# Start-up of a fused cross-attention and MoE block: setup transposes and copies interleaved with the first pair iteration on TensorE and ScalarE

A Trainium2 kernel in raw Bass, reviewed for correctness before it was run.

## The reference

~~~python
import numpy as np
import jax
import jax.numpy as jnp
def _softmax(x, axis=-1):
    return jax.nn.softmax(x, axis=axis)
def _gelu(x):
    return jax.nn.gelu(x, approximate=True)
def _silu(x):
    return jax.nn.silu(x)
def _sigmoid(x):
    return jax.nn.sigmoid(x)
def _layernorm(x, axis=-1, eps=1e-05):
    m = jnp.mean(x, axis=axis, keepdims=True)
    v = jnp.var(x, axis=axis, keepdims=True)
    return (x - m) / jnp.sqrt(v + eps)
def _scatter_add(tgt, idx, src, axis=0):
    return tgt.at[idx].add(src)
def _segment_sum(src, seg, n):
    return jax.ops.segment_sum(src, seg, n)
kernel_name = 'mk_xattn_ffn_d1_seqx_r4_57a114'
def setup_inputs(seed: int=0):
    np.random.seed(seed)
    _w = jnp.asarray
    def _rec_inputs():
        import jax
        import jax.numpy as jnp
        _rk = jax.random.key(seed)
        x = -0.000125 + 0.9999 * jax.random.normal(jax.random.fold_in(_rk, 1), (2, 1024, 256), jnp.float32)
        _lenS = 1024 - jax.random.randint(jax.random.fold_in(_rk, 7), (2,), 0, max(1, 1024 // 4) + 1, jnp.int32)
        _lenS2 = 77 - jax.random.randint(jax.random.fold_in(_rk, 8), (2,), 0, max(1, 77 // 4) + 1, jnp.int32)
        _ctx_1024P = jax.random.normal(jax.random.fold_in(_rk, 11), (2, 16, 256), jnp.float32)
        _ctx_1024c = jax.random.dirichlet(jax.random.fold_in(_rk, 511), 0.3 * jnp.ones((16,), jnp.float32), (2, 77))
        _ctx_1024t = jnp.einsum('bsk,bkd->bsd', _ctx_1024c, _ctx_1024P)
        _ctx_1024t = _ctx_1024t * jax.lax.rsqrt(jnp.mean(jnp.square(_ctx_1024t)) + 1e-12) * 0.953939
        ctx_1024 = -1.52775e-05 + 0.999936 * (_ctx_1024t + 0.3 * jax.random.normal(jax.random.fold_in(_rk, 611), (2, 77, 256), jnp.float32))
        _validS = jnp.arange(1024)[None, :] < _lenS[:, None]
        _validS2 = jnp.arange(77)[None, :] < _lenS2[:, None]
        _causal = jnp.tril(jnp.ones((1024, 1024), dtype=bool))
        mask_BxS2_if1 = jnp.where(jnp.ones((2, 77), dtype=bool), 1, 0).astype(jnp.int32)
        return (x, ctx_1024, mask_BxS2_if1)
    x, ctx_1024, mask_BxS2_if1 = _rec_inputs()
    def _L0_xattn_setup():
        import jax, jax.numpy as jnp
        import numpy as np
        NEG = -10000.0
        key = jax.random.key(seed)
        k1, k2, k3 = jax.random.split(key, 3)
        B, L, D, H = (16, 512, 256, 256)
        x1 = jax.random.normal(k1, (B, L, D), dtype=jnp.float32)
        x2 = jax.random.normal(k2, (B, L, D), dtype=jnp.float32)
        x2_mask = jnp.ones((B, L), dtype=jnp.int64)
        W = jax.random.normal(k3, (H, D), dtype=jnp.float32) * (1.0 / np.sqrt(D))
        diagonal = jnp.ones((H,), dtype=jnp.float32)
        return {'x1': x1, 'x2': x2, 'x2_mask': x2_mask, 'W': W, 'diagonal': diagonal}
    _L0_xattn_all = _L0_xattn_setup()
    _L0_xattn_in = {k: v for k, v in _L0_xattn_all.items() if k in ('W', 'diagonal')}
    del _L0_xattn_all
    def _L0_ffn_setup():
        import jax, jax.numpy as jnp
        import numpy as np
        D = 256
        H = 4
        HD = D // H
        E = 8
        FF = 1024
        CAP_FACTOR = 1.0
        def _ln(x, g, b, eps=1e-05):
            mu = jnp.mean(x, -1, keepdims=True)
            v = jnp.mean((x - mu) ** 2, -1, keepdims=True)
            return (x - mu) * jax.lax.rsqrt(v + eps) * g + b
        def _mha(x, w, b, ow, ob):
            L, N, _ = x.shape
            qkv = x @ w.T + b
            q, k, v = jnp.split(qkv, 3, axis=-1)
            rh = lambda t: t.reshape(L, N, H, HD).transpose(1, 2, 0, 3)
            q, k, v = (rh(q), rh(k), rh(v))
            scores = jnp.einsum('nhld,nhmd->nhlm', q, k) / np.float32(np.sqrt(HD))
            attn = jax.nn.softmax(scores, axis=-1)
            o = jnp.einsum('nhlm,nhmd->nhld', attn, v).transpose(2, 0, 1, 3).reshape(L, N, D)
            return o @ ow.T + ob
        def _moe(x, wg, w1, b1, w2, b2):
            L, N, _ = x.shape
            S = L * N
            cap = int(CAP_FACTOR * S) // E
            xf = x.reshape(S, D)
            gates = jax.nn.softmax(xf @ wg, axis=-1)
            idx = jnp.argmax(gates, axis=-1)
            mask1 = jax.nn.one_hot(idx, E, dtype=x.dtype)
            loc = jnp.sum((jnp.cumsum(mask1, 0) - 1.0) * mask1, -1).astype(jnp.int32)
            keep = loc < cap
            gate_val = jnp.take_along_axis(gates, idx[:, None], -1)[:, 0]
            slot = jnp.where(keep, idx.astype(jnp.int32) * cap + loc, E * cap)
            disp = jnp.zeros((E * cap, D), x.dtype).at[slot].set(xf, mode='drop')
            disp = disp.reshape(E, cap, D)
            h = jnp.einsum('ecd,edf->ecf', disp, w1) + b1[:, None, :]
            y = (jnp.einsum('ecf,efd->ecd', h, w2) + b2[:, None, :]).reshape(E * cap, D)
            out = jnp.where(keep[:, None], gate_val[:, None] * y[jnp.minimum(slot, E * cap - 1)], 0.0)
            return out.reshape(L, N, D)
        key = jax.random.key(seed)
        ks = jax.random.split(key, 8)
        L, N = (256, 16)
        s = 0.02
        return {'x': jax.random.normal(ks[0], (L, N, D), jnp.float32), 'in_proj_w': jax.random.normal(ks[1], (3 * D, D), jnp.float32) * s, 'in_proj_b': jnp.zeros((3 * D,), jnp.float32), 'out_proj_w': jax.random.normal(ks[2], (D, D), jnp.float32) * s, 'out_proj_b': jnp.zeros((D,), jnp.float32), 'ln1_g': jnp.ones((D,), jnp.float32), 'ln1_b': jnp.zeros((D,), jnp.float32), 'ln2_g': jnp.ones((D,), jnp.float32), 'ln2_b': jnp.zeros((D,), jnp.float32), 'wg': jax.random.normal(ks[3], (D, E), jnp.float32) * s, 'w1': jax.random.normal(ks[4], (E, D, FF), jnp.float32) * s, 'b1': jnp.zeros((E, FF), jnp.float32), 'w2': jax.random.normal(ks[5], (E, FF, D), jnp.float32) * s, 'b2': jnp.zeros((E, D), jnp.float32)}
    _L0_ffn_all = _L0_ffn_setup()
    _L0_ffn_in = {k: v for k, v in _L0_ffn_all.items() if k in ('in_proj_w', 'in_proj_b', 'out_proj_w', 'out_proj_b', 'ln1_g', 'ln1_b', 'ln2_g', 'ln2_b', 'wg', 'w1', 'b1', 'w2', 'b2')}
    del _L0_ffn_all
    return {'x': x, 'ctx_1024': ctx_1024, 'mask_BxS2_if1': mask_BxS2_if1, 'L0_xattn_W': _L0_xattn_in['W'], 'L0_xattn_diagonal': _L0_xattn_in['diagonal'], 'L0_ffn_in_proj_w': _L0_ffn_in['in_proj_w'], 'L0_ffn_in_proj_b': _L0_ffn_in['in_proj_b'], 'L0_ffn_out_proj_w': _L0_ffn_in['out_proj_w'], 'L0_ffn_out_proj_b': _L0_ffn_in['out_proj_b'], 'L0_ffn_ln1_g': _L0_ffn_in['ln1_g'], 'L0_ffn_ln1_b': _L0_ffn_in['ln1_b'], 'L0_ffn_ln2_g': _L0_ffn_in['ln2_g'], 'L0_ffn_ln2_b': _L0_ffn_in['ln2_b'], 'L0_ffn_wg': _L0_ffn_in['wg'], 'L0_ffn_w1': _L0_ffn_in['w1'], 'L0_ffn_b1': _L0_ffn_in['b1'], 'L0_ffn_w2': _L0_ffn_in['w2'], 'L0_ffn_b2': _L0_ffn_in['b2']}
def reference(x, ctx_1024, mask_BxS2_if1, L0_xattn_W, L0_xattn_diagonal, L0_ffn_in_proj_w, L0_ffn_in_proj_b, L0_ffn_out_proj_w, L0_ffn_out_proj_b, L0_ffn_ln1_g, L0_ffn_ln1_b, L0_ffn_ln2_g, L0_ffn_ln2_b, L0_ffn_wg, L0_ffn_w1, L0_ffn_b1, L0_ffn_w2, L0_ffn_b2):
    import jax
    import jax.numpy as jnp
    def _L0_xattn_ref(x1, x2, x2_mask, W, diagonal):
        import jax, jax.numpy as jnp
        import numpy as np
        NEG = -10000.0
        x1_rep = jax.nn.relu(jnp.einsum('bld,hd->blh', x1, W))
        x2_rep = jax.nn.relu(jnp.einsum('bld,hd->blh', x2, W))
        scores = jnp.einsum('bih,bjh->bij', x1_rep * diagonal, x2_rep)
        m = (1.0 - x2_mask.astype(scores.dtype)) * NEG
        alpha = jax.nn.softmax(scores + m[:, None, :], axis=-1)
        return jnp.einsum('bij,bjd->bid', alpha, x2)
    def _L0_ffn_ref(x, in_proj_w, in_proj_b, out_proj_w, out_proj_b, ln1_g, ln1_b, ln2_g, ln2_b, wg, w1, b1, w2, b2):
        import jax, jax.numpy as jnp
        import numpy as np
        D = 256
        H = 4
        HD = D // H
        E = 8
        FF = 1024
        CAP_FACTOR = 1.0
        def _ln(x, g, b, eps=1e-05):
            mu = jnp.mean(x, -1, keepdims=True)
            v = jnp.mean((x - mu) ** 2, -1, keepdims=True)
            return (x - mu) * jax.lax.rsqrt(v + eps) * g + b
        def _mha(x, w, b, ow, ob):
            L, N, _ = x.shape
            qkv = x @ w.T + b
            q, k, v = jnp.split(qkv, 3, axis=-1)
            rh = lambda t: t.reshape(L, N, H, HD).transpose(1, 2, 0, 3)
            q, k, v = (rh(q), rh(k), rh(v))
            scores = jnp.einsum('nhld,nhmd->nhlm', q, k) / np.float32(np.sqrt(HD))
            attn = jax.nn.softmax(scores, axis=-1)
            o = jnp.einsum('nhlm,nhmd->nhld', attn, v).transpose(2, 0, 1, 3).reshape(L, N, D)
            return o @ ow.T + ob
        def _moe(x, wg, w1, b1, w2, b2):
            L, N, _ = x.shape
            S = L * N
            cap = int(CAP_FACTOR * S) // E
            xf = x.reshape(S, D)
            gates = jax.nn.softmax(xf @ wg, axis=-1)
            idx = jnp.argmax(gates, axis=-1)
            mask1 = jax.nn.one_hot(idx, E, dtype=x.dtype)
            loc = jnp.sum((jnp.cumsum(mask1, 0) - 1.0) * mask1, -1).astype(jnp.int32)
            keep = loc < cap
            gate_val = jnp.take_along_axis(gates, idx[:, None], -1)[:, 0]
            slot = jnp.where(keep, idx.astype(jnp.int32) * cap + loc, E * cap)
            disp = jnp.zeros((E * cap, D), x.dtype).at[slot].set(xf, mode='drop')
            disp = disp.reshape(E, cap, D)
            h = jnp.einsum('ecd,edf->ecf', disp, w1) + b1[:, None, :]
            y = (jnp.einsum('ecf,efd->ecd', h, w2) + b2[:, None, :]).reshape(E * cap, D)
            out = jnp.where(keep[:, None], gate_val[:, None] * y[jnp.minimum(slot, E * cap - 1)], 0.0)
            return out.reshape(L, N, D)
        y1 = _ln(x + _mha(x, in_proj_w, in_proj_b, out_proj_w, out_proj_b), ln1_g, ln1_b)
        y2 = _ln(y1 + _moe(y1, wg, w1, b1, w2, b2), ln2_g, ln2_b)
        return y2
    x = x + _L0_xattn_ref(_layernorm(x, axis=-1), ctx_1024, mask_BxS2_if1, L0_xattn_W, L0_xattn_diagonal)
    x = x + _L0_ffn_ref(_layernorm(x, axis=-1), L0_ffn_in_proj_w, L0_ffn_in_proj_b, L0_ffn_out_proj_w, L0_ffn_out_proj_b, L0_ffn_ln1_g, L0_ffn_ln1_b, L0_ffn_ln2_g, L0_ffn_ln2_b, L0_ffn_wg, L0_ffn_w1, L0_ffn_b1, L0_ffn_w2, L0_ffn_b2)
    return x
_drawn_inputs = setup_inputs
def setup_inputs(seed=0):
    import zlib
    import numpy as np
    out = dict(_drawn_inputs(seed))
    spreads = {'L0_xattn_diagonal': (1.0, 0.2),
     'L0_ffn_in_proj_b': (0.0, 0.665),
     'L0_ffn_out_proj_b': (0.0, 0.1),
     'L0_ffn_ln1_g': (1.0, 0.2),
     'L0_ffn_ln1_b': (0.0, 0.1),
     'L0_ffn_ln2_g': (1.0, 0.2),
     'L0_ffn_ln2_b': (0.0, 0.1),
     'L0_ffn_b1': (0.0, 0.8),
     'L0_ffn_b2': (0.0, 0.8)}
    factors = {'L0_ffn_wg': 4.087, 'L0_ffn_w1': 4.37, 'L0_ffn_w2': 4.094}
    for name, (base, spread) in spreads.items():
        noise = np.random.default_rng([zlib.crc32(name.encode()), seed]).standard_normal(out[name].shape)
        drawn = base * np.exp(spread * noise) if base else spread * noise
        out[name] = jnp.asarray(drawn.astype(out[name].dtype))
    for name, factor in factors.items():
        out[name] = (out[name] * factor).astype(out[name].dtype)
    return out
~~~

## The kernel before

This version passed the check below.

Parts that the change does not touch are left out, as marked.

~~~python
from contextlib import ExitStack
import concourse.bass as bass
from concourse import mybir
ALU = mybir.AluOpType
ACT = mybir.ActivationFunctionType
AX = mybir.AxisListType
F32 = mybir.dt.float32
BF16 = mybir.dt.bfloat16
I32 = mybir.dt.int32
P = 128
EPS = 1e-5
NEG = -10000.0
K, V, Q = 0, 1, 2
def block_kernel(nc, x, ctx_in, mask, w_x, diag, w_in, b_in, w_out, b_out, g1, be1, g2, be2,
                 wg, w1, b1, w2, b2, out, xdisp):
    L, N, D = x.shape
    S2 = ctx_in.shape[1]
    E, _, FF = w1.shape
    NJ = N // P
    T = L * NJ
    DC = D // P
    FT = FF // P
    H = 4
    HD = D // H
    CAP = L * N // E
    PW = L * D
    DW = 2 * D + 2
    GATE, TOK = 2 * D, 2 * D + 1
    NTOK = 2 * L * N
    EARLY = NJ - 2
    assert L == 2 and NJ == E and DC == 2 and FT == 8 and NJ % 2 == 0 and CAP == 2 * P
    with ExitStack() as ctx:
        def sb(name, shape, dt=F32):
            return ctx.enter_context(nc.sbuf_tensor(name, shape, dt))
        def sem(name):
            return ctx.enter_context(nc.semaphore(name))
        def bank(name):
            return ctx.enter_context(nc.psum_tensor(name, [P, 512], F32))
# ... lines 39 to 113 left out
        WW = 2 * DC * FF
# ... lines 115 to 133 left out
        TA, TB, WA, WB, AC, BQ, BV, BK = [bank(n) for n in
# ... lines 135 to 174 left out
        def pair(t, j):
            return t[:, bass.ds(j * PW, PW)].rearrange("p (l d) -> p l d", l=L)
        def both(t):
            return t.rearrange("p (l d) -> p l d", l=L)
        @block.sync
        def _(sp):
# ... lines 181 to 184 left out
            for l in range(L):
                sp.dma_start(x_v[:, l, 1:2, :], x_t[:, l, 1:2, :]).then_inc(s_xl1, 16)
            sp.dma_start(win_raw[:, :, :], w_in.rearrange("(c p) d -> p c d", p=P)).then_inc(s_win, 16)
            sp.dma_start(wo_raw[:, :, :], w_out.rearrange("(c p) d -> p c d", p=P)).then_inc(s_wo, 16)
            sp.dma_start(w1_sb[:, 0, :, :], w1[0].rearrange("(c p) f -> p c f", p=P)).then_inc(s_w1[0], 16)
            sp.dma_start(w2_sb[:, 0, :, :], w2[0].rearrange("(t p) d -> p t d", p=P)).then_inc(s_w2[0], 16)
            for n, v in (("bq", b_in[0:D]), ("bv", b_in[2 * D:3 * D]), ("bo", b_out), ("g1", g1), ("be1", be1), ("g2", g2), ("be2", be2)):
                sp.dma_start(rows[n][:, :], v.partition_broadcast(P)).then_inc(s_rows, 16)
            for l in range(L):
                sp.dma_start(x_v[:, l, 2:NJ, :], x_t[:, l, 2:NJ, :]).then_inc(s_xlr, 16)
# ... lines 195 to 201 left out
            with sp.Fori(1, NJ // 2) as i:
                for par in range(2):
                    e = i * 2 + par
                    sp.wait_ge(s_w12p, e - 1)
                    sp.dma_start(w1_sb[:, par, :, :], w1[bass.ds(e, 1)].rearrange("e (c p) f -> p (e c) f", p=P)).then_inc(s_w1[par], 16)
                    sp.wait_ge(s_b12, e - 1)
                    sp.dma_start(w2_sb[:, par, :, :], w2[bass.ds(e, 1)].rearrange("e (t p) d -> p (e t) d", p=P)).then_inc(s_w2[par], 16)
                    sp.wait_ge(s_based, e - 1)
                    sp.dma_start(out_t[:, :, bass.ds(e - 2, 1), :].rearrange("p l j d -> p (l j) d"), pair(base, e - 2)).then_inc(s_bst, 16)
            sp.wait_ge(s_scat[0], 16 * L * EARLY)
            sp.wait_ge(s_scat[1], 16 * L * (NJ - EARLY))
            sp.wait_ge(s_w12p, E)
            sp.wait_ge(s_b12, E)
            for e in range(E):
# ... lines 216 to 223 left out
        def _(pool):
            pool.memset(ident[:, :], 0.0).then_inc(s_ident0, 1)
            pool.wait_ge(s_ident0, 1)
            pool.affine_select(out=ident[:, :], in_=ident[:, :], compare_op=ALU.not_equal, fill=1.0, base=0,
# ... lines 228 to 230 left out
            pool.wait_ge(s_const, 2)
            def rstd(n, j):
                pool.wait_ge(s_var[n], j + 1)
                if n == "z" and j:
                    pool.wait_ge(s_rs[n], j)
                var, dst = (mvz[:, j, :, 1], rsz[:, j, :]) if n == "z" else (mv[n][:, :, 1], rs[n][:, :])
                pool.tensor_tensor(ve[n][:, :], var, epst[:, :], ALU.add).then_inc(s_ve[n], 1)
                pool.wait_ge(s_ve[n], j + 1)
                pool.tensor_tensor(dst, ve[n][:, :], mhalf[:, :], ALU.pow).then_inc(s_rs[n], 1)
# ... lines 240 to 246 left out
                pool.affine_select(out=before[:, :], in_=before[:, :], compare_op=ALU.is_gt, fill=0.0, base=0,
                                   pattern=[[1, P]], channel_multiplier=-1).then_inc(s_const, 1)
                for e in range(E):
                    pool.memset(rev[:, e:e + 1], float(E - e)).then_inc(s_const, 1)
                for l in range(L):
                    pool.memset(sign[:, l:l + 1], 1.0 - 2.0 * l).then_inc(s_const, 1)
                for t in range(T):
                    pool.memset(tokrow[:, t:t + 1], float(t * P - NTOK)).then_inc(s_const, 1)
            def scatter(l, j):
                pool.indirect_dma_start(out=xdisp, out_offset=bass.IndirectOffsetOnAxis(ap=slot[:, l, j:j + 1], axis=0),
                                        in_=disp[:, l * NJ + j, :], in_offset=None,
                                        bounds_check=E * CAP - 1, oob_is_err=False).then_inc(s_scat[j >= EARLY], 16)
            def without_expert(j):
                pool.wait_ge(s_zn, j - 1)
                pool.tensor_tensor(both(zw[:, :]), both(zn[:, :]), rows["g2"][:, :].unsqueeze(1).broadcast_to([P, L, D]), ALU.mult).then_inc(s_zw, 1)
                pool.wait_ge(s_zw, j)
                pool.tensor_tensor(pair(base, j - 2), both(zw[:, :]),
                                   disp_lj[:, bass.ds(j - 2, 1), :, D:2 * D].rearrange("p j l d -> p (j l) d"), ALU.add).then_inc(s_based, 1)
            def step(j, par, cross, proj, ahead):
                if ahead:
                    rstd("x", j + 1)
                if proj:
                    rstd("y", j - 2)
                    rstd("b", j - 2)
                if cross:
                    rstd("h", j)
                    pool.wait_ge(s_xres, j * L + L)
                    pool.tensor_tensor(disp_lj[:, bass.ds(j, 1), :, D:2 * D].rearrange("p j l d -> p (j l) d"), both(xres[:, :]),
                                       rows["be2"][:, :].unsqueeze(1).broadcast_to([P, L, D]), ALU.add).then_inc(s_xb, 1)
                    pool.wait_ge(s_h, j + 1)
                    pool.tensor_tensor(both(hb[:, par, :]), both(h_sb[:, par % 2, :]), rows["bo"][:, :].unsqueeze(1).broadcast_to([P, L, D]), ALU.add).then_inc(s_hb, 1)
                if proj:
                    without_expert(j)
            rstd("x", 0)
            constants()
            pool.wait_ge(s_rows, 16 * 7)
            step(0, 0, True, False, True)
            step(1, 1, True, False, True)
            with pool.Fori(1, NJ // 2 - 1) as i:
                for par in range(2):
                    step(i * 2 + par, par, True, True, True)
            pool.wait_ge(s_zd, 16 * E)
            step(NJ - 2, 0, True, True, True)
            step(NJ - 1, 1, True, True, False)
            pool.wait_ge(s_y1c, EARLY)
            pool.wait_ge(s_slot, L)
            for j in range(EARLY):
                scatter(0, j)
            rstd("y", NJ - 2)
            scatter(1, 0)
            scatter(1, 1)
            rstd("y", NJ - 1)
            for j in range(2, EARLY):
                scatter(1, j)
            rstd("b", NJ - 2)
# ... lines 302 to 312 left out
            for e in range(E):
# ... lines 314 to 318 left out
                for s in range(2):
                    c = (e * 2 + s) * D
                    pool.indirect_dma_start(out=out_rows, out_offset=bass.IndirectOffsetOnAxis(ap=toki[:, e, s:s + 1], axis=0),
                                            in_=zo[:, c:c + D], in_offset=None,
                                            bounds_check=L * N - 1, oob_is_err=False).then_inc(s_out, 16)
        @block.scalar
        def _(act):
            act.dma_start(mask_i[:, :], mask.rearrange("l s -> (l s)").partition_broadcast(P)).then_inc(s_small, 16)
            act.dma_start(diag_sb[:, :], diag.rearrange("(c p) -> c p", p=P)).then_inc(s_small, 16)
            act.dma_start(wg_sb[:, :, :], wg.rearrange("(c p) e -> p c e", p=P)).then_inc(s_small, 16)
            act.dma_start(b1_sb[:, :], b1).then_inc(s_small, 16)
            def copy(dst, src, done):
                act.activation(dst, src, ACT.Copy).then_inc(done, 1)
            act.wait_ge(s_wxT, 1)
            copy(wT[:, :, :].rearrange("p c h -> p (c h)"), TB[:, :], s_setT)
            act.wait_ge(s_ctxT, 1)
            copy(ctxT[:, :, :].rearrange("p c s -> p (c s)"), WA[:, 0:DC * L * S2], s_setT)
            act.wait_ge(s_b1T, 1)
            copy(b1T[:, :, :].rearrange("p t e -> p (t e)"), AC[:, 0:FT * E], s_dn)
            act.activation(ndcol[:, :], AC[:, FT * E:FT * E + DC], ACT.Copy, scale=-1.0).then_inc(s_w12, 1)
            act.wait_ge(s_winT, 3)
            for n, b in enumerate((BQ, BV, BK)):
                copy(winT[:, :, n * D:(n + 1) * D], b[:, :].rearrange("p (c o) -> p c o", c=DC), (s_wT, s_setT, s_lg)[n])
            act.wait_ge(s_woT, 1)
            copy(woT[:, :, :].rearrange("p c o -> p (c o)"), TA[:, :], s_y1T)
            def w1T_copy(j, k):
                act.wait_ge(s_wTp, j * 4 + (k + 1))
                b = (WA, WB)[k % 2]
                copy(w1T[:, 2 * k:2 * k + 2, :].rearrange("p t d -> p (t d)"), b[:, :], s_wT)
            def w12_copy(e):
                act.wait_ge(s_w12p, e + 1)
                copy(w12[:, bass.ds(e * (DC * D), DC * D)], AC[:, :], s_w12)
            def gates(n, a, b):
                act.wait_ge(s_gsh, n)
                act.activation(gex[:, :, a:b, :].rearrange("p l j e -> p l (j e)"), gsh[:, :, a:b, :].rearrange("p l j e -> p l (j e)"), ACT.Exp).then_inc(s_gex, 1)
            def hT_copy(j):
                act.wait_ge(s_hTp, j)
                copy(hT[:, :, :].rearrange("p c n -> p (c n)"), TA[:, :], s_hT)
            def oT_copy(j, b=TA):
                act.wait_ge(s_oTp, j - 1)
                copy(oT[:, :, :].rearrange("p c n -> p (c n)"), b[:, :], s_oT)
            def kvd_copy(j):
                act.wait_ge(s_kp, j)
                copy(kvd[:, :], BK[:, :], s_kvd)
# ... lines 363 to 365 left out
            def y1_copies(j, par):
                act.wait_ge(s_y1Tp, j - 1)
                copy(y1T[:, :, :].rearrange("p c n -> p (c n)"), TA[:, :], s_y1T)
                copy(disp_lj[:, bass.ds(j - 2, 1), :, 0:D].rearrange("p j l d -> p (j l) d"), both(y1[:, par, :]), s_y1c)
            def xnT_copy(j):
                act.wait_ge(s_xnTp, j + 1)
                copy(xnT[:, :, :].rearrange("p c n -> p (c n)"), TB[:, :], s_xnT)
            def x1T_relu(j):
                act.wait_ge(s_x1p, j + 1)
                act.activation(x1T[:, :, :].rearrange("p c n -> p (c n)"), TB[:, :], ACT.Relu).then_inc(s_x1, 1)
            def scores_exp(j):
                act.wait_ge(s_shift, j + 1)
                for l in range(L):
                    last = act.activation(probs[:, l, :], shifted[:, l, :], ACT.Exp, scale=-1.0,
                                          bias=nmax[:, l:l + 1], accum_out=esum[:, l:l + 1])
                last.then_inc(s_probs, 1)
            def probsT_copy(j):
                act.wait_ge(s_prTp, j + 1)
                copy(probsT[:, :], TB[0:S2, 256:512], s_prT)
            xnT_copy(0)
            w1T_copy(0, 0)
            x1T_relu(0)
            w1T_copy(0, 1)
            scores_exp(0)
            probsT_copy(0)
            w1T_copy(0, 2)
            w1T_copy(0, 3)
            xnT_copy(1)
            x1T_relu(1)
            hT_copy(1)
            scores_exp(1)
            probsT_copy(1)
            kvd_copy(1)
            w12_copy(0)
            with act.Fori(1, NJ // 2) as i:
                for par in range(2):
                    j = i * 2 + par
                    w1T_copy(j - 1, 0)
                    pair_exp(j - 1)
                    w1T_copy(j - 1, 1)
                    xnT_copy(j)
                    hT_copy(j)
                    oT_copy(j)
                    x1T_relu(j)
                    kvd_copy(j)
                    w1T_copy(j - 1, 2)
                    w1T_copy(j - 1, 3)
                    scores_exp(j)
                    probsT_copy(j)
                    y1_copies(j, par)
                    w12_copy(j - 1)
# ... lines 417 to 444 left out
        def _(dve):
            def norm_stats(n, src, j, steps, at, rstd=True):
                for l in range(L):
                    dve.bn_stats(st[n][:, l, :], src[:, l, :]).then_inc(s_ln[n], 1)
# ... lines 449 to 469 left out
            def cross_a(j):
# ... lines 471 to 473 left out
                if not isinstance(j, int) or j > 0:
                    dve.wait_ge(s_xb, j)
                dve.wait_ge(s_ln["h"], j * 3 + 1)
                for l in range(L):
                    dve.scalar_tensor_tensor(xres[:, l * D:(l + 1) * D], TB[:, l * D:(l + 1) * D], rsum[:, l:l + 1],
                                             x_sb[:, bass.ds(j * PW + l * D, D)], ALU.mult, ALU.add).then_inc(s_xres, 1)
                dve.wait_ge(s_xres, j * L + L)
                norm_stats("h", both(xres[:, :]), j, 3, 1, False)
            def cross_b(j, par):
                dve.wait_ge(s_rs["h"], j + 1)
                if not isinstance(j, int) or j > 1:
                    dve.wait_ge(s_hb, j - 1)
                for l in range(L):
                    last = normed("h", h_sb[:, par, l * D:(l + 1) * D], xres[:, l * D:(l + 1) * D], l)
                last.then_inc(s_h, 1)
            def diff(j):
                dve.wait_ge(s_hT, j)
                dve.tensor_tensor(hdT[:, :, :], hT[:, :, 0:P], hT[:, :, P:2 * P], ALU.subtract).then_inc(s_hd, 1)
            NATT = 10
            def attention_bias(j):
                dve.wait_ge(s_qp, j)
                dve.tensor_tensor(qb[:, 0:D], BQ[:, 0:D], rows["bq"][:, :], ALU.add).then_inc(s_att, 1)
                dve.tensor_tensor(qb[:, D:2 * D], BV[:, D:2 * D], rows["bq"][:, :], ALU.add).then_inc(s_att, 1)
                dve.tensor_tensor(v1b[:, :], BV[:, 0:D], rows["bv"][:, :], ALU.add).then_inc(s_qv, 1)
            def attention_a(j):
                base = (j - 1) * NATT
                dve.wait_ge(s_kvd, j)
                dve.wait_ge(s_att, base + 2)
                dve.tensor_tensor(both(prod[:, :]), both(qb[:, :]), kvd[:, 0:D].unsqueeze(1).broadcast_to([P, L, D]), ALU.mult).then_inc(s_att, 1)
                dve.wait_ge(s_att, base + 3)
                dve.tensor_reduce(dsc[:, :], prod[:, :].rearrange("p (g d) -> p g d", d=HD), AX.X, ALU.add).then_inc(s_att, 1)
                dve.wait_ge(s_att, base + 4)
                dve.tensor_scalar(dm[:, 0, :], dsc[:, :], 0.0, None, ALU.min).then_inc(s_att, 1)
                dve.tensor_scalar(dm[:, 1, :], dsc[:, :], -1.0, 0.0, ALU.mult, ALU.min).then_inc(s_pd, 1)
            def attention_b(j):
                base = (j - 1) * NATT
                dve.wait_ge(s_pe2, j)
                dve.tensor_tensor(psum2[:, :], pe2[:, 0, :], pe2[:, 1, :], ALU.add).then_inc(s_att, 1)
                dve.wait_ge(s_att, base + 6)
                dve.reciprocal(prec[:, :], psum2[:, :]).then_inc(s_att, 1)
# ... lines 514 to 516 left out
                for l in range(L):
                    dve.tensor_tensor(prod[:, l * D:(l + 1) * D].rearrange("p (h d) -> p h d", d=HD),
                                             kvd[:, D:2 * D].rearrange("p (h d) -> p h d", d=HD),
                                             pr[:, l * H:(l + 1) * H].unsqueeze(2).broadcast_to([P, H, HD]), ALU.mult).then_inc(s_att, 1)
                dve.wait_ge(s_att, base + 10)
                if not isinstance(j, int) or j > 1:
                    dve.wait_ge(s_oTp, j - 1)
                for l in range(L):
                    dve.tensor_tensor(o_sb[:, l * D:(l + 1) * D], prod[:, l * D:(l + 1) * D], v1b[:, :], ALU.add).then_inc(s_o, 1)
            def project_a(j, par, b=TA):
                dve.wait_ge(s_prp, j - 1)
                dve.wait_ge(s_hb, j - 1)
                dve.tensor_tensor(r_sb[:, :], b[:, :], hb[:, par, :], ALU.add).then_inc(s_r, 1)
                dve.wait_ge(s_r, j - 1)
                norm_stats("y", both(r_sb[:, :]), j - 2, 4, 0, False)
            def project_b(j, par):
                dve.wait_ge(s_var["y"], j - 1)
                for l in range(L):
                    dve.scalar_tensor_tensor(rg[:, l * D:(l + 1) * D], r_sb[:, l * D:(l + 1) * D], mv["y"][:, l, 0:1],
                                             rows["g1"][:, :], ALU.subtract, ALU.mult).then_inc(s_ln["y"], 1)
                dve.wait_ge(s_rs["y"], j - 1)
                dve.wait_ge(s_ln["y"], (j - 2) * 4 + 4)
# ... lines 539 to 552 left out
            def logits_copy(j):
                dve.wait_ge(s_lgp, j - 1)
                dve.tensor_copy(logits[:, :, bass.ds(j - 2, 1), :].rearrange("p l j e -> p (l j) e"),
                                BK[:, 0:L * E].rearrange("p (l e) -> p l e", l=L)).then_inc(s_lg, 1)
            def bias_sum(e, loaded, par):
                dve.wait_ge(s_w2[par], loaded)
# ... lines 559 to 568 left out
                dve.wait_ge(s_bp, e * FT + FT)
                dve.tensor_tensor(odd, odd, b12t[:, :], ALU.add).then_inc(s_b12, 1)
            def step(j, loaded, par, last=False):
                diff(j)
                if not last:
# ... lines 574 to 584 left out
                attention_b(j)
                base_norm(j, par)
                logits_copy(j)
            dve.wait_ge(s_xl0, 16 * L)
            cross_in(0)
            dve.wait_ge(s_small, 64)
            dve.tensor_scalar(nmask[:, :, :].rearrange("p l s -> p (l s)"), mask_i[:, :], 1.0, NEG, ALU.subtract, ALU.mult).then_inc(s_nm, 1)
            dve.wait_ge(s_w12, 1)
            dve.wait_ge(s_x2, 1)
            for c in range(DC):
                last = dve.tensor_scalar(x2n[:, c, :], WB[:, c * L * S2:(c + 1) * L * S2], 0.0, ndcol[:, c:c + 1], ALU.max, ALU.mult)
            last.then_inc(s_x2n, 1)
            dve.wait_ge(s_xl1, 16 * L)
            dve.wait_ge(s_xnTp, 1)
            cross_in(1)
            scores_shift(0)
            cross_a(0)
            cross_b(0, 0)
            dve.wait_ge(s_rows, 16 * 7)
            scores_shift(1)
            diff(1)
            dve.wait_ge(s_xlr, 16 * L)
            dve.wait_ge(s_xnTp, 2)
            cross_in(2)
            attention_bias(1)
            cross_a(1)
            attention_a(1)
            cross_b(1, 1)
            attention_b(1)
            dve.wait_ge(s_dn, 1)
            dve.wait_ge(s_b2, 16)
            bias_sum(0, 16, 0)
            with dve.Fori(1, NJ // 2 - 1) as i:
                for par in range(2):
                    step(i * 2 + par, i * 16 + par * 16, par)
            step(NJ - 2, (NJ // 2 - 1) * 16, 0)
            step(NJ - 1, NJ // 2 * 16, 1, True)
            n = [0]
            def then(ins):
                n[0] += 1
                ins.then_inc(s_g, 1)
                dve.wait_ge(s_g, n[0])
            def choose(k, a, b):
                lg = logits[:, :, a:b, :]
                wide = lambda t: t[:, :, a:b].unsqueeze(3).broadcast_to([P, L, b - a, E])
                revb = rev[:, :].unsqueeze(1).unsqueeze(1).broadcast_to([P, L, b - a, E])
                dve.wait_ge(s_lg, b + 1)
                then(dve.tensor_reduce(gmax[:, :, a:b], lg, AX.X, ALU.max))
                then(dve.tensor_tensor(ismax[:, :, a:b, :], lg, wide(gmax), ALU.is_ge))
# ... lines 634 to 637 left out
            def route(k, a, b):
# ... lines 639 to 656 left out
                for l in range(L):
                    dve.scalar_tensor_tensor(slot[:, l, a:b], slotf[:, l, a:b], float(E * CAP + l * (CAP - 1)), over[:, l, a:b],
                                             ALU.add, ALU.add).then_inc(s_slot, 1)
            diff(NJ)
            dve.wait_ge(s_const, 2 + 2 + E + L + T)
# ... lines 662 to 679 left out
            def expert_sum(e):
                dve.wait_ge(s_yep, e + 1)
                for s in range(2):
                    c = (e * 2 + s) * D
                    dve.scalar_tensor_tensor(zt[:, c:c + D], ye_banks[e % 3][:, s * D:(s + 1) * D], slots[:, e, s, GATE:GATE + 1],
                                             slots[:, e, s, 0:D], ALU.mult, ALU.add).then_inc(s_z, 1)
                dve.tensor_scalar(toki[:, e, :], slots[:, e, :, TOK], float(NTOK), None, ALU.add).then_inc(s_z, 1)
            def sum_stats(e):
                dve.wait_ge(s_z, e * 3 + 3)
# ... lines 689 to 700 left out
            def gained(e):
                zs = both(zo[:, e * 2 * D:(e + 1) * 2 * D])
                dve.wait_ge(s_zh, e + 1)
                dve.tensor_tensor(zs, zs, rows["g2"][:, :].unsqueeze(1).broadcast_to([P, 2, D]), ALU.mult).then_inc(s_zg, 1)
            def expert_out(e):
                zs = both(zo[:, e * 2 * D:(e + 1) * 2 * D])
                dve.wait_ge(s_zg, e + 1)
                dve.tensor_tensor(zs, zs, slots[:, e, :, D:2 * D], ALU.add).then_inc(s_zo, 1)
            dve.wait_ge(s_based, NJ)
            for e in range(E + 2):
# ... lines 711 to 723 left out
        def _(pe):
# ... lines 725 to 727 left out
            for c in range(DC):
                for h in range(DC):
                    last = pe.transpose(TB[:, c * D + h * P:c * D + (h + 1) * P], w_raw[:, h, c * P:(c + 1) * P], ident[:, :])
            last.then_inc(s_wxT, 1)
            pe.wait_ge(s_ctx, 16)
            for c in range(DC):
                for l in range(L):
                    last = pe.transpose(WA[:, (c * L + l) * S2:(c * L + l + 1) * S2], ctx_sb[:, l, c * P:(c + 1) * P], ident[0:S2, 0:S2])
            last.then_inc(s_ctxT, 1)
            pe.wait_ge(s_small, 64)
            for t in range(FT):
                last = pe.transpose(AC[:, t * E:(t + 1) * E], b1_sb[:, t * P:(t + 1) * P], ident[0:E, 0:E])
            pe.transpose(AC[:, FT * E:FT * E + DC], diag_sb[:, :], ident[0:DC, 0:DC]).then_inc(s_b1T, 1)
            pe.wait_ge(s_setT, 2)
            for h in range(DC):
                for c in range(DC):
                    last = pe.matmul(WB[:, h * L * S2:(h + 1) * L * S2], wT[:, c, h * P:(h + 1) * P], ctxT[:, c, :], start=(c == 0), stop=(c == DC - 1))
            last.then_inc(s_x2, 1)
            pe.wait_ge(s_win, 16)
            for n, b in enumerate((BQ, BV, BK)):
                for c in range(DC):
                    for a in range(DC):
                        o = ((n + 1) % 3) * DC + a
                        last = pe.transpose(b[:, c * D + a * P:c * D + (a + 1) * P], win_raw[:, o, c * P:(c + 1) * P], ident[:, :])
                last.then_inc(s_winT, 1)
            pe.wait_ge(s_wo, 16)
            for c in range(DC):
                for a in range(DC):
                    last = pe.transpose(TA[:, c * D + a * P:c * D + (a + 1) * P], wo_raw[:, a, c * P:(c + 1) * P], ident[:, :])
            last.then_inc(s_woT, 1)
            pe.wait_ge(s_x2n, 1)
            pe.wait_ge(s_setT, 3)
            pe.wait_ge(s_wT, 1)
            pe.wait_ge(s_y1T, 1)
            pe.wait_ge(s_lg, 1)
            pe.wait_ge(s_dn, 1)
            pe.wait_ge(s_w12, 1)
            def w1_transpose(e, k, par):
                b = (WA, WB)[k % 2]
                pe.wait_ge(s_wT, e * 4 + (k if k >= 2 else 1))
                for a in range(2):
                    for c in range(DC):
                        last = pe.transpose(b[:, a * D + c * P:a * D + (c + 1) * P], w1_sb[:, par, c, (2 * k + a) * P:(2 * k + a + 1) * P], ident[:, :])
                last.then_inc(s_wTp, 1)
            def w12_part(c, t0, t1, par):
                for t in range(t0, t1):
                    last = pe.matmul(AC[:, c * D:(c + 1) * D], w1T[:, t, c * P:(c + 1) * P], w2_sb[:, par, t, :], start=(t == 0), stop=(t == FT - 1))
                return last
            def w12_begin(e, loaded, par):
                pe.wait_ge(s_w2[par], loaded)
                pe.wait_ge(s_w12, e + 1)
                pe.wait_ge(s_wT, e * 4 + 2)
                w12_part(0, 0, 2, par)
            def transposes(b, src):
                for c in range(DC):
# ... lines 783 to 794 left out
            def key_value_diff(j):
                pe.wait_ge(s_hd, j)
                if not isinstance(j, int) or j > 1:
                    pe.wait_ge(s_kvd, j - 1)
                    pe.wait_ge(s_lg, j - 1)
                for c in range(DC):
                    last = pe.matmul(BK[:, :], hdT[:, c, :], winT[:, c, K * D:(V + 1) * D], start=(c == 0), stop=(c == DC - 1))
                last.then_inc(s_kp, 1)
            def out_projection(j, b=TA):
                pe.wait_ge(s_oT, j - 1)
                for l in range(L):
# ... lines 806 to 808 left out
            def y1_transposes(j, par):
                pe.wait_ge(s_y1, j - 1)
                transposes(TA, y1[:, par, :]).then_inc(s_y1Tp, 1)
            def router_logits(j):
                pe.wait_ge(s_y1T, j)
                for l in range(L):
                    for c in range(DC):
                        last = pe.matmul(BK[:, l * E:(l + 1) * E], y1T[:, c, l * P:(l + 1) * P], wg_sb[:, c, :], start=(c == 0), stop=(c == DC - 1))
                last.then_inc(s_lgp, 1)
            def xn_transposes(j):
                pe.wait_ge(s_xn, j + 1)
                if not isinstance(j, int) or j > 0:
                    pe.wait_ge(s_xres, j * L)
                transposes(TB, xn[:, :]).then_inc(s_xnTp, 1)
            def x1_rep(j):
                pe.wait_ge(s_xnT, j + 1)
                for h in range(DC):
                    for c in range(DC):
                        last = pe.matmul(TB[:, h * L * P:(h + 1) * L * P], wT[:, c, h * P:(h + 1) * P], xnT[:, c, :], start=(c == 0), stop=(c == DC - 1))
                last.then_inc(s_x1p, 1)
            def scores(j):
                pe.wait_ge(s_x1, j + 1)
                for l in range(L):
                    for c in range(DC):
                        last = pe.matmul(TB[:, l * S2:(l + 1) * S2], x1T[:, c, l * P:(l + 1) * P], x2n[:, c, l * S2:(l + 1) * S2], start=(c == 0), stop=(c == DC - 1))
                last.then_inc(s_scp, 1)
            def probs_transposes(j):
                pe.wait_ge(s_probs, j + 1)
                for l in range(L):
                    last = pe.transpose(TB[0:S2, 256 + l * P:256 + (l + 1) * P], probs[:, l, :], ident[:, :])
                last.then_inc(s_prTp, 1)
            def attended(j):
                pe.wait_ge(s_prT, j + 1)
                for l in range(L):
                    last = pe.matmul(TB[:, l * D:(l + 1) * D], probsT[:, l * P:(l + 1) * P], ctx_sb[:, l, :], start=True, stop=True)
                last.then_inc(s_attp, 1)
            def h_transposes(j, par):
                pe.wait_ge(s_h, j)
                if not isinstance(j, int) or j > 1:
                    pe.wait_ge(s_y1T, j - 1)
                transposes(TA, h_sb[:, 1 - par, :]).then_inc(s_hTp, 1)
            def o_transposes(j, b=TA):
                pe.wait_ge(s_o, j * L - L)
                transposes(b, o_sb[:, :]).then_inc(s_oTp, 1)
            def step(j, loaded, par):
                e = j - 1
                b = 1 - par
# ... lines 856 to 860 left out
                h_transposes(j, par)
                pe.wait_ge(s_wT, e * 4 + 3)
                w12_part(0, 2, 4, b)
                query_value(j)
# ... lines 865 to 870 left out
                scores(j)
                pe.wait_ge(s_wT, e * 4 + 5)
                w12_part(0, 4, 8, b)
                probs_transposes(j)
                w12_part(1, 0, 4, b)
                attended(j)
                y1_transposes(j, par)
                w12_part(1, 4, 8, b).then_inc(s_w12p, 1)
                pe.wait_ge(s_kvd, j)
                router_logits(j)
            def count(t, l, f, b, last=False):
                pe.matmul(places[:, :, l, f:b, :], onesb[:, :], hot[:, 0, l, t, :].unsqueeze(1).unsqueeze(1).broadcast_to([P, 2, b - f, E]),
                          start=False, stop=False)
            def count_first(t, a, b, last=False):
                return pe.matmul(places[:, 0, 1, a:b, :], onesb[:, :], hot[:, 0, 0, t, :].unsqueeze(1).broadcast_to([P, b - a, E]),
                                 start=False, stop=last)
            def places_begin(k, a, b):
                if k == 1:
                    pe.wait_ge(s_xres, NJ * L)
                    pe.matmul(TB[:, 2 * T * E:2 * T * E + 1], before[:, :], onesb[:, 0:1], start=True, stop=True)
                else:
                    pe.wait_ge(s_slot, L)
                pe.matmul(places[:, :, :, a:b, :].rearrange("p r l j e -> p (r l) (j e)"), onesb[:, :],
                          before[:, 0:1].unsqueeze(1).broadcast_to([P, 2 * L, (b - a) * E]), start=True, stop=False)
                for t in range(a):
                    for l in range(L):
                        count(t, l, a, b)
                    count_first(t, a, b)
            def places_end(k, a, b):
                pe.wait_ge(s_hot, k)
                for r in range(2):
                    pe.matmul(places[:, r, :, a:b, :].rearrange("p l j e -> p l (j e)"), before[:, :],
                              hot[:, 0, :, a:b, :].rearrange("p l j e -> p l (j e)"), start=False, stop=False)
                for t in range(a, b):
                    for l in range(L):
                        if t + 1 < b:
                            count(t, l, t + 1, b)
                    last = count_first(t, a, b, t == b - 1)
                last.then_inc(s_pos, 1)
            xn_transposes(0)
            pe.wait_ge(s_w1[0], 16)
            w1_transpose(0, 0, 0)
            x1_rep(0)
            w1_transpose(0, 1, 0)
            scores(0)
            w12_begin(0, 16, 0)
            probs_transposes(0)
            w1_transpose(0, 2, 0)
            attended(0)
            w1_transpose(0, 3, 0)
            w12_part(0, 2, 4, 0)
            xn_transposes(1)
            pe.wait_ge(s_wT, 5)
            w12_part(0, 4, 6, 0)
            x1_rep(1)
            w12_part(0, 6, 8, 0)
            h_transposes(1, 1)
            scores(1)
            query_value(1)
            key_value_diff(1)
            probs_transposes(1)
            w12_part(1, 0, 2, 0)
            attended(1)
            w12_part(1, 2, 8, 0).then_inc(s_w12p, 1)
            with pe.Fori(1, NJ // 2) as i:
                for par in range(2):
                    step(i * 2 + par, i * 16 + par * 16, par)
            pe.wait_ge(s_w1[1], NJ // 2 * 16)
            w1_transpose(E - 1, 0, 1)
            w1_transpose(E - 1, 1, 1)
            w12_begin(E - 1, NJ // 2 * 16, 1)
            h_transposes(NJ, 0)
            pe.wait_ge(s_wT, (E - 1) * 4 + 3)
            w12_part(0, 2, 4, 1)
            query_value(NJ)
            places_begin(1, 0, EARLY)
            places_end(1, 0, EARLY)
            key_value_diff(NJ)
            o_transposes(NJ)
            w1_transpose(E - 1, 2, 1)
            out_projection(NJ)
            w1_transpose(E - 1, 3, 1)
            pe.wait_ge(s_wT, E * 4 + 1)
            w12_part(0, 4, 6, 1)
            pe.wait_ge(s_qv, NJ)
# ... lines 956 to 964 left out
            places_begin(2, EARLY, NJ)
            pe.wait_ge(s_lg, NJ)
            router_logits(NJ + 1)
            w12_part(1, 4, 6, 1)
            places_end(2, EARLY, NJ)
            w12_part(1, 6, 8, 1).then_inc(s_w12p, 1)
            def bias(e):
                pe.matmul(ye_banks[e % 3][:, :].rearrange("p (s d) -> p s d", s=2), ones[:, :],
                          b12p[:, e * D:(e + 1) * D].unsqueeze(1).broadcast_to([P, 2, D]), start=True, stop=False)
            def slots_transposed(e):
# ... lines 975 to 981 left out
                last.then_inc(s_xeTp, 1)
            pe.wait_ge(s_lg, NJ + 1)
            pe.wait_ge(s_r, NJ)
            pe.wait_ge(s_slot, 2 * L)
# ... lines 986 to 989 left out
            bias(2)
            pe.wait_ge(s_w12, E + 1)
            slots_transposed(0)
            slots_transposed(1)
# ... lines 994 to 1006 left out
_INS = ["x", "ctx_1024", "mask_BxS2_if1", "L0_xattn_W", "L0_xattn_diagonal", "L0_ffn_in_proj_w", "L0_ffn_in_proj_b",
        "L0_ffn_out_proj_w", "L0_ffn_out_proj_b", "L0_ffn_ln1_g", "L0_ffn_ln1_b", "L0_ffn_ln2_g", "L0_ffn_ln2_b",
        "L0_ffn_wg", "L0_ffn_w1", "L0_ffn_b1", "L0_ffn_w2", "L0_ffn_b2"]
def kernel(**inputs):
# ... lines 1011 to 1015 left out
    for name in _INS:
        a = np.ascontiguousarray(inputs[name])
        arrays["in_" + name] = a
        args.append(nc.dram_tensor("in_" + name, a.shape, mybir.dt.from_np(a.dtype), kind="ExternalInput").ap())
    shape = inputs["x"].shape
    args.append(nc.dram_tensor("out_x", shape, F32, kind="ExternalOutput").ap())
    args.append(nc.dram_tensor("slot_rows", [shape[0] * shape[1], 2 * shape[2] + 2], F32, kind="Internal").ap())
# ... lines 1023 to 1026 left out
~~~

## The change

The kernel used to transpose and copy all of `in_proj_w` and `out_proj_w` before the first cross-attention step could begin. This version turns that setup into small helpers (`win_transposes`, `wo_transposes`, `winT_copy`, `woT_copy`) and slots them between the stages of iteration 0, so TensorE and ScalarE fill each other's gaps. The block of TensorE waits that closed the setup is split up: five of the waits go in front of later uses, and `s_wT` ≥ 1 and `s_w12` ≥ 1 are left to the waits already inside `w1_transpose` and `w12_begin`. On GpSimd and VectorE the wait for the broadcast parameter rows moves later, so the first normalisations do not depend on those loads.

~~~diff
--- before.py
+++ after.py
@@ -261,27 +261,31 @@
                 pool.tensor_tensor(both(zw[:, :]), both(zn[:, :]), rows["g2"][:, :].unsqueeze(1).broadcast_to([P, L, D]), ALU.mult).then_inc(s_zw, 1)
                 pool.wait_ge(s_zw, j)
                 pool.tensor_tensor(pair(base, j - 2), both(zw[:, :]),
                                    disp_lj[:, bass.ds(j - 2, 1), :, D:2 * D].rearrange("p j l d -> p (j l) d"), ALU.add).then_inc(s_based, 1)
+            def kept_rows(j, par):
+                pool.wait_ge(s_xres, j * L + L)
+                pool.tensor_tensor(disp_lj[:, bass.ds(j, 1), :, D:2 * D].rearrange("p j l d -> p (j l) d"), both(xres[:, :]),
+                                   rows["be2"][:, :].unsqueeze(1).broadcast_to([P, L, D]), ALU.add).then_inc(s_xb, 1)
+                pool.wait_ge(s_h, j + 1)
+                pool.tensor_tensor(both(hb[:, par, :]), both(h_sb[:, par % 2, :]), rows["bo"][:, :].unsqueeze(1).broadcast_to([P, L, D]), ALU.add).then_inc(s_hb, 1)
             def step(j, par, cross, proj, ahead):
                 if ahead:
                     rstd("x", j + 1)
                 if proj:
                     rstd("y", j - 2)
                     rstd("b", j - 2)
                 if cross:
                     rstd("h", j)
-                    pool.wait_ge(s_xres, j * L + L)
-                    pool.tensor_tensor(disp_lj[:, bass.ds(j, 1), :, D:2 * D].rearrange("p j l d -> p (j l) d"), both(xres[:, :]),
-                                       rows["be2"][:, :].unsqueeze(1).broadcast_to([P, L, D]), ALU.add).then_inc(s_xb, 1)
-                    pool.wait_ge(s_h, j + 1)
-                    pool.tensor_tensor(both(hb[:, par, :]), both(h_sb[:, par % 2, :]), rows["bo"][:, :].unsqueeze(1).broadcast_to([P, L, D]), ALU.add).then_inc(s_hb, 1)
+                    kept_rows(j, par)
                 if proj:
                     without_expert(j)
             rstd("x", 0)
             constants()
+            rstd("x", 1)
+            rstd("h", 0)
             pool.wait_ge(s_rows, 16 * 7)
-            step(0, 0, True, False, True)
+            kept_rows(0, 0)
             step(1, 1, True, False, True)
             with pool.Fori(1, NJ // 2 - 1) as i:
                 for par in range(2):
                     step(i * 2 + par, par, True, True, True)
@@ -335,13 +339,14 @@
             copy(ctxT[:, :, :].rearrange("p c s -> p (c s)"), WA[:, 0:DC * L * S2], s_setT)
             act.wait_ge(s_b1T, 1)
             copy(b1T[:, :, :].rearrange("p t e -> p (t e)"), AC[:, 0:FT * E], s_dn)
             act.activation(ndcol[:, :], AC[:, FT * E:FT * E + DC], ACT.Copy, scale=-1.0).then_inc(s_w12, 1)
-            act.wait_ge(s_winT, 3)
-            for n, b in enumerate((BQ, BV, BK)):
-                copy(winT[:, :, n * D:(n + 1) * D], b[:, :].rearrange("p (c o) -> p c o", c=DC), (s_wT, s_setT, s_lg)[n])
-            act.wait_ge(s_woT, 1)
-            copy(woT[:, :, :].rearrange("p c o -> p (c o)"), TA[:, :], s_y1T)
+            def winT_copy(n):
+                act.wait_ge(s_winT, n + 1)
+                copy(winT[:, :, n * D:(n + 1) * D], (BQ, BV, BK)[n][:, :].rearrange("p (c o) -> p c o", c=DC), (s_wT, s_setT, s_lg)[n])
+            def woT_copy():
+                act.wait_ge(s_woT, 1)
+                copy(woT[:, :, :].rearrange("p c o -> p (c o)"), TA[:, :], s_y1T)
             def w1T_copy(j, k):
                 act.wait_ge(s_wTp, j * 4 + (k + 1))
                 b = (WA, WB)[k % 2]
                 copy(w1T[:, 2 * k:2 * k + 2, :].rearrange("p t d -> p (t d)"), b[:, :], s_wT)
@@ -382,21 +387,25 @@
             def probsT_copy(j):
                 act.wait_ge(s_prTp, j + 1)
                 copy(probsT[:, :], TB[0:S2, 256:512], s_prT)
             xnT_copy(0)
+            winT_copy(0)
+            x1T_relu(0)
+            winT_copy(1)
+            winT_copy(2)
+            scores_exp(0)
+            woT_copy()
+            probsT_copy(0)
             w1T_copy(0, 0)
-            x1T_relu(0)
             w1T_copy(0, 1)
-            scores_exp(0)
-            probsT_copy(0)
+            xnT_copy(1)
             w1T_copy(0, 2)
+            x1T_relu(1)
             w1T_copy(0, 3)
-            xnT_copy(1)
-            x1T_relu(1)
             hT_copy(1)
             scores_exp(1)
+            kvd_copy(1)
             probsT_copy(1)
-            kvd_copy(1)
             w12_copy(0)
             with act.Fori(1, NJ // 2) as i:
                 for par in range(2):
                     j = i * 2 + par
@@ -599,14 +608,14 @@
             cross_in(1)
             scores_shift(0)
             cross_a(0)
             cross_b(0, 0)
-            dve.wait_ge(s_rows, 16 * 7)
             scores_shift(1)
             diff(1)
             dve.wait_ge(s_xlr, 16 * L)
             dve.wait_ge(s_xnTp, 2)
             cross_in(2)
+            dve.wait_ge(s_rows, 16 * 7)
             attention_bias(1)
             cross_a(1)
             attention_a(1)
             cross_b(1, 1)
@@ -742,27 +751,21 @@
             for h in range(DC):
                 for c in range(DC):
                     last = pe.matmul(WB[:, h * L * S2:(h + 1) * L * S2], wT[:, c, h * P:(h + 1) * P], ctxT[:, c, :], start=(c == 0), stop=(c == DC - 1))
             last.then_inc(s_x2, 1)
-            pe.wait_ge(s_win, 16)
-            for n, b in enumerate((BQ, BV, BK)):
+            def win_transposes(n, b):
+                pe.wait_ge(s_win, 16)
                 for c in range(DC):
                     for a in range(DC):
                         o = ((n + 1) % 3) * DC + a
                         last = pe.transpose(b[:, c * D + a * P:c * D + (a + 1) * P], win_raw[:, o, c * P:(c + 1) * P], ident[:, :])
                 last.then_inc(s_winT, 1)
-            pe.wait_ge(s_wo, 16)
-            for c in range(DC):
-                for a in range(DC):
-                    last = pe.transpose(TA[:, c * D + a * P:c * D + (a + 1) * P], wo_raw[:, a, c * P:(c + 1) * P], ident[:, :])
-            last.then_inc(s_woT, 1)
-            pe.wait_ge(s_x2n, 1)
-            pe.wait_ge(s_setT, 3)
-            pe.wait_ge(s_wT, 1)
-            pe.wait_ge(s_y1T, 1)
-            pe.wait_ge(s_lg, 1)
-            pe.wait_ge(s_dn, 1)
-            pe.wait_ge(s_w12, 1)
+            def wo_transposes():
+                pe.wait_ge(s_wo, 16)
+                for c in range(DC):
+                    for a in range(DC):
+                        last = pe.transpose(TA[:, c * D + a * P:c * D + (a + 1) * P], wo_raw[:, a, c * P:(c + 1) * P], ident[:, :])
+                last.then_inc(s_woT, 1)
             def w1_transpose(e, k, par):
                 b = (WA, WB)[k % 2]
                 pe.wait_ge(s_wT, e * 4 + (k if k >= 2 else 1))
                 for a in range(2):
@@ -907,32 +910,41 @@
                             count(t, l, t + 1, b)
                     last = count_first(t, a, b, t == b - 1)
                 last.then_inc(s_pos, 1)
             xn_transposes(0)
+            win_transposes(0, BQ)
+            x1_rep(0)
+            win_transposes(1, BV)
+            win_transposes(2, BK)
+            pe.wait_ge(s_x2n, 1)
+            scores(0)
+            wo_transposes()
+            probs_transposes(0)
             pe.wait_ge(s_w1[0], 16)
             w1_transpose(0, 0, 0)
-            x1_rep(0)
+            attended(0)
             w1_transpose(0, 1, 0)
-            scores(0)
+            xn_transposes(1)
+            w1_transpose(0, 2, 0)
+            pe.wait_ge(s_dn, 1)
             w12_begin(0, 16, 0)
-            probs_transposes(0)
-            w1_transpose(0, 2, 0)
-            attended(0)
+            x1_rep(1)
             w1_transpose(0, 3, 0)
+            pe.wait_ge(s_wT, 4)
             w12_part(0, 2, 4, 0)
-            xn_transposes(1)
+            pe.wait_ge(s_y1T, 1)
+            h_transposes(1, 1)
             pe.wait_ge(s_wT, 5)
             w12_part(0, 4, 6, 0)
-            x1_rep(1)
-            w12_part(0, 6, 8, 0)
-            h_transposes(1, 1)
             scores(1)
+            pe.wait_ge(s_setT, 3)
             query_value(1)
+            pe.wait_ge(s_lg, 1)
             key_value_diff(1)
             probs_transposes(1)
-            w12_part(1, 0, 2, 0)
+            w12_part(0, 6, 8, 0)
             attended(1)
-            w12_part(1, 2, 8, 0).then_inc(s_w12p, 1)
+            w12_part(1, 0, 8, 0).then_inc(s_w12p, 1)
             with pe.Fori(1, NJ // 2) as i:
                 for par in range(2):
                     step(i * 2 + par, i * 16 + par * 16, par)
             pe.wait_ge(s_w1[1], NJ // 2 * 16)
~~~

## The check

The check is the build for the chip, then a run in the instruction-level simulator with its race detector on. The run must end, and the outputs must be finite and agree with the reference within bounds. The ways it can end:

A. it passes
B. a data race: two accesses to the same memory (SBUF, PSUM or DRAM) that nothing orders, a PSUM bank conflict among them
C. a semaphore race: a wait that different increments can meet, or an increment or clear that is not ordered with a wait and can change what the wait sees
D. deadlock or hang: instructions wait on each other for ever, whether the build finds the cycle, the simulator stops, or the run times out
E. NaN or inf turns up in an output or on the way
F. wrong values: finite, but they differ from the reference by more than the check allows
G. a read of memory that was never written or still holds another tile's data, or an access out of bounds
H. the build refuses the kernel: no space, an operand or instruction that the hardware rules do not allow, or a check of the builder such as low-precision accumulation
I. the chip stops the program with an error

## The review, before the run

The main risk is the scattering of seven TensorE waits, so each one was traced to the bank it guards.

**PSUM banks**
- TB: the `wT` copy is covered by `pe.wait_ge(s_setT, 2)` before the x2 matmul. From there `s_xnT`, `s_x1`, `s_probs`, `s_prT` and `s_xres` (`j * L` = 2 for `xn_transposes(1)`) hand the bank over in turn. Safe.
- WA: the ctxT read is covered by `s_setT` ≥ 2. `w1_transpose(0, 2, 0)` waits for `s_wT` ≥ 2, which is `w1T_copy(0, 0)`, because `winT_copy(0)` supplies count 1.
- WB: VectorE reads it for `x2n`. `pe.wait_ge(s_x2n, 1)` precedes `scores(0)`, hence also `w1_transpose(0, 1, 0)`. The k=3 transpose waits for 3, which is `w1T_copy(0, 1)`.
- AC: `s_dn` ≥ 1 is in front of `w12_begin`, whose own `s_w12` ≥ 1 covers `ndcol`.
- TA: `s_y1T` ≥ 1 (woT copied) precedes `h_transposes(1, 1)`.
- BQ, BV, BK: `s_wT` ≥ 5 and `s_setT` ≥ 3 precede `query_value(1)`. `s_lg` ≥ 1 precedes `key_value_diff(1)`.

**Accumulation in AC**
The Trainium skill's PSUM page says that a starting matmul clears the written bits of the whole bank over its quadrants. A `c=1` start during the `c=0` group would therefore spoil it. The order is t 0–2, 2–4, 4–6, 6–8 for c=0, then `w12_part(1, 0, 8, 0)`, so it is safe. Reads of `w1T` need counts 2, 3, 4 and 5; the waits give 2, 4, 5 and 5.

**Least trusted place**
`query_value(1)` uses the Q third of `winT`, which `winT_copy(2)` writes and marks on `s_lg`. TensorE waits for `s_lg` only after `query_value(1)`. However, `pe.wait_ge(s_wT, 5)` comes earlier, and the fifth increment is `w1T_copy(0, 3)`, later on ScalarE than `winT_copy(2)`. The old version already relied on a later ScalarE increment covering earlier instructions: in `scores_exp` only `last` increments `s_probs`, yet both halves are read. The read is ordered.

**Semaphore counts**
- `s_wT` is incremented only by ScalarE: winT 1, then w1T 2 to 5. The loop's `e * 4 + 1` = 5 still fits.
- `s_setT` reaches 3 through `winT_copy(1)`.
- `s_lg` mixes ScalarE and VectorE, but `logits_copy(2)` needs `s_lgp`, which TensorE produces after its `s_lg` ≥ 1 wait. No foreign increment can meet that wait.
- `s_y1T` starts at 1 from woT, before any `y1_copies`.

**Deadlock**
- ScalarE's new order matches TensorE's: xnT0, win0, x1rep0, win1, win2, scores0, wo, probsT0, w1T0, w1T1, xnT1, w1T2, x1rep1, w1T3, hT1.
- `kvd_copy(1)` now precedes `probsT_copy(1)`. TensorE does `key_value_diff(1)` before `probs_transposes(1)`, and `diff(1)` needs only `s_hT`. `scores_exp(1)` comes before both copies. No cycle.
- VectorE's `cross_in(2)` needs GpSimd's `rstd("x", 2)`. That follows `kept_rows(0, 0)`, which needs the row loads, `s_xres` 2 and `s_h` 1, all produced earlier.

**Moved row waits**
`kept_rows(0, 0)` and `attention_bias(1)` stay behind `wait_ge(s_rows, 16 * 7)`. `rstd` uses only `epst` and `mhalf`. `scores_shift` and `cross_in` already ran ahead of that wait for earlier indices.

**SBUF reuse**
- `xnT`, `x1T`, `probs` and `probsT` are rewritten for j=1 only after a TensorE increment later than their j=0 readers.
- `w1T` is rewritten for e=1 only after `w1_transpose(1, 0)`, which follows the last `w12_part`.
- `win_raw` and `wo_raw` are read later than before. Their allocation is not shown, so an alias cannot be excluded. `kept_rows(0, 0)` and `cross_b(0, 0)` come only after `attended(0)`, past both reads.

Arithmetic, shapes and summation order are unchanged.

Chances: A 89%, B 5%, C 1.5%, D 2%, E 0.5%, F 1%, G 0.5%, H 0.4%, I 0.1%.

Forecast: A

## The result

The version passed the check.

## Which parts matter

Each of these was run through the same check:

- the change without its part at lines 273 to 283 (from `pool.wait_ge(s_xres, j * L + L)`) of the kernel before: passed the check
- the change without its part at lines 753 to 934 (from `pe.wait_ge(s_wo, 16)`) of the kernel before: deadlocked ("DeadlockException: Deadlock detected! / simulate(): machine quiescent with 28 timeline(s) still parked — deadlock: /   core 0 I-1970: parked on SemWait { wait: SyncWait { sync_type: semaphore, id: 124, ant_name: Some("setup_transposes_copied"), wait_mode: sem_ge_imm, wait_value: Some(3), wait_reg: None }, receive_overhead_ns: 12 }")

## Why

The change breaks up seven TensorE waits that used to stand together before `xn_transposes(0)`: five move in front of later uses, and `s_wT` ≥ 1 and `s_w12` ≥ 1 are left to the waits already inside `w1_transpose` and `w12_begin`. The `winT` and `woT` copies on ScalarE move in between the stages of the first cross-attention step. Both orders have to move together. One of the runs shows this for the ScalarE order moving without the TensorE order.

**Order of the two engines.** With the TensorE part left out (old lines 753 to 934), the run deadlocked on "setup_transposes_copied" at `wait_value: Some(3)`.
- The name fits `s_setT`, whose declaration is left out. The only wait for 3 shown on it is the old `pe.wait_ge(s_setT, 3)`. In the TensorE code it stands before `xn_transposes(0)`.
- The third increment comes from `winT_copy(1)`. In the new ScalarE code that stands after `xnT_copy(0)`, which waits for `s_xnTp` ≥ 1 from `xn_transposes(0)`.
- So TensorE, parked early, waits for ScalarE's `winT_copy(1)`. ScalarE, parked at `xnT_copy(0)`, waits for TensorE's later `xn_transposes(0)`.
- It is not shown whether the `win_transposes` definition stayed in that version. This cycle is there either way.

In the full change, `win_transposes(0, BQ)`, `win_transposes(1, BV)` and `win_transposes(2, BK)` come after `xn_transposes(0)`, in the same order as the ScalarE copies. `pe.wait_ge(s_setT, 3)` stands just before `query_value(1)`, so the copy it asks for can run.

**`x2n` and bank WB.** `pe.wait_ge(s_x2n, 1)` stands before `scores(0)`. It orders VectorE's writes of `x2n` before that read. It also orders VectorE's reads of WB before `w1_transpose(0, 1, 0)`, which itself waits only for `s_wT` ≥ 1. Dropping it would leave `scores(0)` ordered only by `s_x1`. That chain comes through `cross_in(0)`, which VectorE does before writing `x2n`, so the read would race (not run).

**Bank AC.** `pe.wait_ge(s_dn, 1)` and the `s_w12` wait in `w12_begin` let ScalarE finish reading AC. The c=0 half then runs as t 0–2, 2–4, 4–6 and 6–8 before `w12_part(1, 0, 8, 0)` starts c=1. The Trainium skill's PSUM page says that a starting matmul clears the written bits of the whole bank over its quadrants. A c=1 start placed earlier would therefore make later c=0 matmuls overwrite their partial sum (not run).

**Count of `s_wT`.** `winT_copy(0)` gives 1, and the four `w1T_copy(0, k)` give 2 to 5. `w12_part(0, 2, 4, 0)` needs 3 and follows `pe.wait_ge(s_wT, 4)`. The next two parts need 4 and 5 and follow `pe.wait_ge(s_wT, 5)`.

**Q third of `winT`.** `winT_copy(2)` writes it and increments `s_lg`, but `pe.wait_ge(s_lg, 1)` stands after `query_value(1)`. The order comes from later ScalarE increments that TensorE has already seen, among them `s_prT` ≥ 1 in `attended(0)`, `s_xnT` ≥ 2 in `x1_rep(1)`, and `s_wT` ≥ 5. The passing run shows that the race detector accepts this.

**GpSimd and the row loads.** The version without the part at old lines 273 to 283 also passed. The earlier `rstd("x", 1)` and `rstd("h", 0)` are therefore not needed for a correct result. Users of `rows` still follow a wait: `kept_rows(0, 0)` on GpSimd and `attention_bias(1)` on VectorE.

**Not settled.** No run removes a single one of the scattered waits. Several, such as `pe.wait_ge(s_y1T, 1)`, look implied by ScalarE order and may be redundant. The body of `query_value` and the SBUF allocations lie in lines left out.

## On a chip

The read of the Q third in `query_value(1)` rests on later ScalarE increments implying that the earlier `winT_copy(2)` has landed; the simulator accepts this. The Trainium skill's PSUM page calls the ScalarE queue strict FIFO and says attached increments fire on completion, but nothing shown states that an earlier ScalarE write has landed by the time a later instruction's increment fires.

## The review in hindsight

The forecast was right. The step that decided it was the bank-by-bank trace of the split waits, together with matching ScalarE's new order against TensorE's: "ScalarE's new order matches TensorE's". The deadlock in the run without the TensorE part shows that the change depends on this match.

The place named as least trusted, `query_value(1)` before the `s_lg` wait, was worked out correctly. The review rested it on `s_wT` ≥ 5 alone. Several earlier waits on the same path cover it as well, among them `pe.wait_ge(s_prT, j + 1)` in `attended(0)` and `pe.wait_ge(s_xnT, j + 1)` in `x1_rep(1)`. The conclusion stands; the further waits rest on the same ScalarE order.

The treatment of the moved row waits also agrees with the runs: the version that kept the old GpSimd order passed too.

## What to carry to other kernels

When setup work is interleaved with the first iterations, write the two engines' new orders side by side and check that every wait stands after the instructions the other engine must see before it can signal. Moving the copies on one engine and leaving the block of waits on the other made a cycle here. When a block of waits is split, list for each wait the banks and buffers it guarded, and find the first use of each in the new order. In a PSUM bank with two accumulation groups, also check that the second group's starting matmul still follows the last matmul of the first.
